# A change to a kernel

A Trainium2 kernel in raw Bass. Each change is traced through the code before it is run; then its result is given, and at the end why.

## The inputs

From the reference program:

~~~python
kernel_name = 'mk_gnn_ffn_d1_gnn_r8_8d9202'
~~~

The reference program's inputs, by name, type and shape:

~~~text
x: float32 [6250, 256]
src: int32 [206250]
dst: int32 [206250]
L0_gnn_W: float32 [256, 256]
L0_gnn_b: float32 [256]
L0_gnn_prelu_a: float32 [256]
L0_ffn_Wr: float32 [256, 8]
L0_ffn_br: float32 [8]
L0_ffn_W1: float32 [8, 256, 512]
L0_ffn_b1: float32 [8, 512]
L0_ffn_W2: float32 [8, 512, 256]
L0_ffn_b2: float32 [8, 256]
L0_ffn_gamma: float32 [256]
L0_ffn_beta: float32 [256]
~~~

## The kernel

This version passes the check below. Parts that the changes do not touch are left out, as marked.

~~~python
import itertools
from contextlib import ExitStack
import concourse.bass as bass
from concourse import mybir
ALU = mybir.AluOpType
ACT = mybir.ActivationFunctionType
AXX = mybir.AxisListType.X
F32 = mybir.dt.float32
F32R = mybir.dt.float32r
BF16 = mybir.dt.bfloat16
I32 = mybir.dt.int32
U32 = mybir.dt.uint32
ds = bass.ds
P = 128
# ... lines 15 to 22 left out
ROWS = GROUPS * CPG
STEPS = 4
SG = GROUPS // STEPS
SC = SG * CPG
PAIR = 2
SEGS = 12
SLOTS = 8
USED = 7
U = 9
# ... lines 32 to 40 stand in the diff
def padded_edges(E):
    return P * edge_columns(E) + max(P * U, P * GCH, edge_columns(E))
def gnn_ffn_kernel(nc, a, out, E):
    x, src, dst, pairs = a["x"], a["src"], a["dst"], a["pairs"]
    N, D = out.shape
    NX, _, F = a["W1"].shape
    T = -(-N // P)
    REST = N - (T - 1) * P
    KD, KF = D // P, F // P
# ... lines 50 to 56 left out
    WIN = [(lo * T, hi * T) for lo, hi in WINDOWS]
# ... lines 58 to 67 left out
    GT = 3
# ... lines 69 to 74 left out
    assert COUNT_AT + GROUPS == T
    assert FIX_ENDS[-1] == HELD and FIX_ENDS[HELD - 1] < FIRST
    ROOT = float(D) ** 0.5
    WARM = (12, 12, 8)
    CF = TOP_K * KF
# ... lines 80 to 93 stand in the diff
        return [m * GCH + j for j in range(lo, hi) if j < GCH]
    def followers(i, s):
        return [n + RING for n in chunks(i, s) if n + RING < NGATH * GCH] if i < ND else []
    assert T % 4 == 1 and T == NG * GT + 1 and NG % 2 == 0
    assert T * P << POS_BITS < 1 << 24 and COLS % SEGS == 0 and SEG <= 256 and SEGS * USED % SC == 0
    assert HSTEPS % 2 == 0 and STEPS % 2 == 0 and KEYS <= 512 and MID <= 256
    assert CUTS == (WINDOWS[0][0], WINDOWS[1][0], WINDOWS[0][1], WINDOWS[2][0], WINDOWS[1][1], WINDOWS[2][1]) and CUTS[0] == 0 and CUTS[-1] == GN
    x1_dram = nc.dram_tensor("x1_dram", (T * P, D), F32, kind="Internal").ap()
    h_table = nc.dram_tensor("h_table", (T * P, 2 * D), F32, kind="Internal").ap()
    with ExitStack() as ctx:
        def sb(name, shape, dt=F32):
            return ctx.enter_context(nc.sbuf_tensor(name, shape, dt))
        def sem(name):
            return ctx.enter_context(nc.semaphore(name))
# ... lines 108 to 114 left out
        ones = sb("ones", [P, P])
        zero = sb("zero", [P, P])
        dinv = sb("dinv", [P, T])
        eps = sb("eps", [P, 1])
        neg_half = sb("neg_half", [P, 1])
        bias_bc = sb("bias_bc", [P, D])
# ... lines 121 to 153 left out
        scale = sb("scale", [P, T])
        mvb = sb("mvb", [P, 2])
        mean = sb("mean", [P, T])
        sd = sb("sd", [P, T])
        sd1 = sb("sd1", [P, T])
        rstd = sb("rstd", [P, T])
        shift = sb("shift", [P, T])
        stats = sb("stats", [P, 6])
# ... lines 162 to 169 stand in the diff
        route = sb("route", [1, 12, NX])
        route_ix = sb("route_ix", [1, 8], U32)
        zmean = sb("zmean", [P, KD])
# ... lines 173 to 179 left out
        RING_AT = TAB_AT - RING * (2 * D + P) * WORD - 2 * GCH * 2 * WORD - 64
# ... lines 181 to 199 left out
        W = room("W", [P, KD, D + 1])
        below = room("below", [P, NCUT, ROWS])
        before = room("before", [T, NCUT, T])
# ... lines 203 to 270 left out
        banks = [ctx.enter_context(nc.psum_tensor(f"bank{i}", [P, 512], F32)) for i in range(8)]
        h_ps, turn_ps, deg = banks[0:2], banks[2:4], banks[4]
        cum_ps, off_ps, flag_ps = banks[5], banks[6], banks[7]
        adj_ps, acc, zsum, rt_ps = banks[0:SG], banks[4:6], banks[6], banks[7]
        first_ps = banks[4:7]
        acc_row = banks[6]
# ... lines 277 to 330 left out
        row_in = [sem(f"row_in{u}") for u in range(RING)]
# ... lines 332 to 340 left out
        bank_ready = sem("bank_ready")
# ... lines 342 to 351 stand in the diff
        zacc_clear = sem("zacc_clear")
        zsum_done = sem("zsum_done")
# ... lines 354 to 367 left out
        zsum_ready = sem("zsum_ready")
# ... lines 369 to 373 left out
        b1_ready = sem("b1_ready")
# ... lines 375 to 381 stand in the diff
        z_made = sem("z_made")
# ... lines 383 to 399 left out
        EPI = 8
# ... lines 401 to 406 left out
        def hold(eng, semaphore, value):
            eng.wait_ge(semaphore, value)
            if not isinstance(value, int):
                eng.sem_inc(held, 1)
        def tile_landed(d):
# ... lines 412 to 420 stand in the diff
            return tab[:, t, 0:D]
# ... lines 422 to 425 left out
        def tab_made(eng):
            eng.wait_ge(lo_made, T - HELD)
            eng.wait_ge(lo_fixed, HELD)
        def is_dense(eng):
            eng.wait_ge(flag_ready, 1)
            return eng.value_load(flag[0:1, 0:1], min_val=0, max_val=EDGES + CPG * T * ROWS + T) == 0
        def by_runs(eng):
            eng.wait_ge(runs_flag_ready, 1)
# ... lines 434 to 449 left out
        def _(sp):
# ... lines 451 to 461 left out
            def load_late():
                sp.dma_start(b1_rows[:, :], a["b1"].rearrange("e (k p) -> (e k) p", p=P)).then_inc(late_in, 16)
                for buf, name in ((gamma_bc, "gamma"), (beta_bc, "beta")):
                    sp.dma_start(buf[:, :], a[name].rearrange("(o n) -> o n", o=1).to_broadcast([P, D])).then_inc(late_in, 16)
            def load_list(m):
                at = sp.value_load(starts[0:1, GATHERED[m]:GATHERED[m] + 1], min_val=0, max_val=2 * EDGES)
                sp.dma_start(lists[:, m % 2, :, :], pairs.rearrange("e s -> (e s)")[ds(at, 2 * P * GCH)].rearrange("(p c s) -> p c s", c=GCH, s=2)).then_inc(list_in[m % 2], 16)
            with sp.If(is_dense(sp)):
                for lo, hi in TABLE_PARTS:
                    if lo < HELD:
                        sp.wait_ge(lo_fixed, hi)
                    else:
                        sp.wait_ge(lo_made, hi - HELD)
                    sp.dma_start(h_table[lo * P:hi * P, :].rearrange("(t p) d -> p t d", p=P), tab[:, lo:hi, :].bitcast(F32)).then_inc(h_kept, 16)
                sp.wait_ge(starts_ready, 1)
                tab_made(sp)
# ... lines 478 to 484 stand in the diff
                        sp.dma_start(xin[:, d % 2, :], x[(d + 2) * P:(d + 3) * P, :]).then_inc(tile_by_sp[d % 2], 16)
                    if d in GATHERED[:NGATH - 2]:
                        m = GATHERED.index(d)
                        sp.wait_ge(row_used, (m + 1) * GCH)
                        load_list(m + 2)
                    if d == GATHERED[-1]:
                        sp.wait_ge(row_used, NGATH * GCH)
                        load_late()
                for d in (T - 2, T - 1):
                    landed, value = x1_landed(d)
                    sp.wait_ge(landed, value)
                sp.sem_inc(x1_out, T)
# ... lines 497 to 528 left out
        def _(pool):
# ... lines 530 to 544 left out
            for buf, value in ((order[:, :], 0.0), (zero[:, :], 0.0), (before[:, :, :], 1.0),
                               (below[:, :, :], 1.0), (neg_half[:, :], -0.5)):
                g.memset(buf, value).then_inc(consts, 1)
# ... lines 548 to 552 left out
            for i, node in enumerate(CUTS):
                cols = below[:, i, :].rearrange("p (j g) -> p j g", j=CPG)
                g.affine_select(out=cols, in_=cols, compare_op=ALU.is_gt, fill=0.0, base=node,
# ... lines 556 to 578 stand in the diff
                    g.dma_start(x1f[:, k, :, :], x1_group(k, GT)).then_inc(x1_in[k], 16)
            with pool.If(is_dense(pool)):
                def load_edges(i):
                    k = i % 2
                    pool.wait_ge(raw_free, i + 1)
                    g.tensor_copy(edge_ix[k][:, :], starts[:, DENSE[i]:DENSE[i] + 1]).then_inc(edge_ix_ready, 1)
# ... lines 585 to 594 left out
                def gather(n):
                    m, c, u = n // GCH, n % GCH, n % RING
                    if n == 0:
                        pool.wait_ge(h_kept, 16 * len(TABLE_PARTS))
                    if c == 0:
                        pool.wait_ge(list_in[m % 2], m // 2 * 16 + 16)
                    if n >= RING:
                        pool.wait_ge(row_used, n - RING + 1)
                    g.indirect_dma_start(
                        out=row[:, u, :].bitcast(F32), out_offset=None, in_=h_table,
                        in_offset=bass.IndirectOffsetOnAxis(ap=lists[:, m % 2, c, 0:1], axis=0),
                        bounds_check=T * P - 1).then_inc(row_in[u], 16)
                def ends(i):
                    d = DENSE[i]
                    if i + 4 < ND:
# ... lines 610 to 631 stand in the diff
                            load_tile(d + 2, d % 2)
                        landed, value = x1_landed(d)
                        pool.wait_ge(landed, value)
# ... lines 635 to 641 left out
                add_loop(1)
# ... lines 643 to 648 stand in the diff
                for buf, pattern, m in ((gpos, [[RANGE, NRANGE]], COLS), (block_node, [[P, T]], 0), (batch_starts, [[BATCH, MAXB]], 0)):
# ... lines 650 to 652 left out
                def gathers(d, nodes):
                    load_tile(d, 0)
                    _, n, first = block_edges(pool, d)
                    with pool.Fori(0, n) as j:
                        b = first + j
                        for h, (lo, hi) in enumerate(PARTS):
                            pool.wait_ge(src_in[h], (b + 1) * 16)
                            for u in range(lo, hi):
                                hold(pool, slot_free, b * U + (u + 1))
                                g.indirect_dma_start(
# ... lines 663 to 669 stand in the diff
                with pool.Fori(0, T - 1) as d:
                    gathers(d, P)
                gathers(T - 1, REST)
                pool.wait_ge(acc_ready, T)
                pool.wait_ge(x1_out, T + 2)
                load_x1()
            def bc(row, n):
                return row[:, :].rearrange("p (o d) -> p o d", o=1).to_broadcast([P, n, D])
            def prepare(gr, k, n, ahead):
                hold(pool, done, gr * (2 * GT) + 2 * GT)
                hold(pool, z_made, gr * GT + n)
                g.tensor_tensor(zb[:, k, 0:n, :], zf[:, k, 0:n, :], bc(b2w, n), ALU.add).then_inc(prep, 1)
# ... lines 682 to 712 left out
        def _(dve):
# ... lines 714 to 895 left out
            def x1_sum(d, sums):
# ... lines 897 to 915 stand in the diff
                    landed, value = tile_landed(d)
                    dve.wait_ge(landed, value)
# ... lines 918 to 935 stand in the diff
                    source, target = raw[:, k, :, 0], raw[:, k, :, 1]
# ... lines 937 to 940 left out
                    v.scalar_tensor_tensor(out=place_row[:, :], in0=blk_i[:, :], scalar=float(-P), in1=source, op0=ALU.mult, op1=ALU.add).then_inc(decoded, 1)
                    v.scalar_tensor_tensor(out=wide[:, :], in0=target, scalar=float(T), in1=blk_i[:, :], op0=ALU.mult, op1=ALU.add).then_inc(decoded, 1)
                    dve.wait_ge(decoded, b * 4 + 4)
                    dve.sem_inc(raw_free, 1)
                    v.tensor_scalar(key_row[:, :], wide[:, :], first_key[:, DENSE[b]:DENSE[b] + 1], float(MID), ALU.add, ALU.min).then_inc(decoded, 1)
# ... lines 946 to 953 left out
                def key_rows(b, k, s, j):
                    lo, hi = WIN[j]
# ... lines 956 to 964 left out
                def hot_rows(i, s):
                    for n in chunks(i, s):
                        m, c, u = n // GCH, n % GCH, n % RING
                        if c == 0:
                            dve.wait_ge(list_in[m % 2], m // 2 * 16 + 16)
                            v.tensor_scalar(own_dst[:, :], lists[:, m % 2, :, 1], float(-P * GATHERED[m]), None, ALU.add).then_inc(own_dst_made, 1)
                            dve.wait_ge(own_dst_made, m + 1)
                        if n >= RING:
                            dve.wait_ge(row_used, n - RING + 1)
                        v.tensor_scalar(hot_row[:, u, :], iota[:, :], own_dst[:, c:c + 1], None, ALU.is_equal).then_inc(hot_row_made, 1)
                def rows_of(b):
                    k = b % 2
                    d = DENSE[b - 2]
                    beside = b > 2 and d - 1 in GATHERED
                    hot_step(b, k, 0)
                    if b + 1 < ND:
                        decode(b + 1)
# ... lines 982 to 988 stand in the diff
                    hot_rows(b - 1, 2)
                    hot_step(b, k, 2)
                    if beside:
                        x1_stats(d - 1, (d - 1) % 2, 0)
                    elif b > 1:
                        x1_sum(d, acc[k])
# ... lines 995 to 1001 stand in the diff
                among = pro[0]
# ... lines 1003 to 1005 left out
                for s in range(STEPS):
# ... lines 1007 to 1011 left out
                last_tiles(between)
# ... lines 1013 to 1038 stand in the diff
                last_tiles({})
                v.tensor_copy(ident_r[:, :], ident[:, :]).then_inc(consts, 1)
# ... lines 1041 to 1047 left out
                def over_blocks(r):
                    return r[:, :].rearrange("p (o g) -> p o g", o=1).to_broadcast(shape)
                node_b = block_node[:, :].rearrange("p (t o) -> p t o", o=1).to_broadcast(shape)
# ... lines 1051 to 1084 left out
                dve.sem_inc(table_ready, 1)
                with dve.Fori(0, T) as d:
                    _, n, first = block_edges(dve, d)
                    with dve.Fori(0, n) as j:
# ... lines 1089 to 1091 left out
                        v.tensor_scalar(dst_loc[:, :], dst_ix[:, :], block_node[:, ds(d, 1)], None, ALU.subtract).then_inc(loc_ready, 1)
                        dve.wait_ge(loc_ready, b + 1)
                        dve.sem_inc(dst_free, 1)
                        for u in range(U):
                            dve.wait_ge(slot_free, b * U + (u + 1))
# ... lines 1097 to 1105 stand in the diff
                ins.then_inc(rt, 1)
# ... lines 1107 to 1112 left out
            dve.wait_ge(zsum_ready, 1)
            rstep(v.tensor_scalar(zmean[:, :], zsum[:, 0:KD], 1.0 / N, None, ALU.mult))
            dve.wait_ge(rt_pe, 1)
            rstep(v.scalar_tensor_tensor(out=row(0), in0=rt_ps[0:1, 0:NX], scalar=-1.0, in1=br[:, :], op0=ALU.mult, op1=ALU.subtract))
# ... lines 1117 to 1227 left out
        @block.scalar
# ... lines 1229 to 1235 stand in the diff
            s.activation(sd1[:, 0:1], eps[:, :], ACT.Sqrt)
            act.wait_ge(rise_made, 1)
            s.activation(unused_rise[:, :], rise[:, :], ACT.Relu, scale=-1.0, accum_out=fall[:, :]).then_inc(fall_made, 1)
            def keep_xT(t):
# ... lines 1240 to 1242 left out
                s.copy(xT[t % 4], turn_ps[t % 2][:, 0:D]).then_inc(xT_kept, 1)
            def keep_h(t):
                act.wait_ge(h_made, t + 1)
                if t < HELD:
                    s.copy(y_tab[:, t, D - 1:2 * D], h_ps[t % 2][:, 0:D + 1]).then_inc(y_kept, 1)
# ... lines 1248 to 1257 left out
            def tile_step(t, then=None):
# ... lines 1259 to 1270 left out
                if t == ROOT_AT:
                    act.wait_ge(deg_kept, 1)
                    s.activation(sd[:, :], deg_sb[:, :], ACT.Sqrt, bias=ones[:, 0:1]).then_inc(root_made, 1)
                    act.wait_ge(root_in, 1)
                    s.activation(sd1[:, 0:FIRST], scale[:, 0:FIRST], ACT.Sqrt).then_inc(root_made, 1)
                if t == KEY_AT:
                    act.wait_ge(iota_made, 3)
                    s.copy(iota_key[:, :, :], iota_wide[:, :].rearrange("p (n o) -> p n o", o=1).to_broadcast([P, KEYS, PAIR])).then_inc(key_made, 1)
# ... lines 1279 to 1281 left out
                tile_step(t)
# ... lines 1283 to 1296 stand in the diff
                    s.copy(turned[:, k, :, :].rearrange("p v r -> p (v r)"), edge_ps).then_inc(turned_kept, 1)
                def keep_counts(b, k, s_):
                    for j in range(SG):
                        act.wait_ge(bank_ready, b * (STEPS * SG) + (s_ * SG + j + 1 + 2 * SG))
                        at = (s_ * SG + j) * GN
                        s.copy(adj[k][:, :].rearrange("p (q n) -> p q n", n=P)[:, :, at:at + GN],
                               adj_ps[j][:, 0:KEYS].rearrange("p (n q) -> p q n", q=T)).then_inc(bank_kept, 1)
                def keep_first(i):
                    act.wait_ge(bank_ready, i + 1 + 2 * SG)
                    s.copy(adj[0][:, :].rearrange("p (q n) -> p q n", n=P)[:, :, i * GN:(i + 1) * GN],
                           first_ps[i % 3][:, 0:KEYS].rearrange("p (n q) -> p q n", q=T)).then_inc(bank_kept, 1)
                def counts(b):
                    k = b % 2
                    d = DENSE[b - 2]
# ... lines 1311 to 1324 stand in the diff
                            deviation(d - 1)
# ... lines 1326 to 1328 left out
                keep_edges(1, 1)
# ... lines 1330 to 1345 stand in the diff
                             accum_out=route[0:1, 8, total_at:total_at + 1]).then_inc(rt_act, 1)
            def normalise_again(g, k, n, loaded, first=0):
# ... lines 1348 to 1350 left out
                for m in range(first, n):
                    t = g * GT + m
                    s.activation(zf[:, k, m, :], x1f[:, k, m, :], ACT.Identity, scale=rstd[:, ds(t, 1)], bias=shift[:, ds(t, 1)]).then_inc(z_made, 1)
            def keep_z(g, k, n):
                act.wait_ge(z_turned, g + 3)
                for q in range(KD):
                    s.copy(zTh[:, k, q, 0:n], zt_ps[q][:, 0:n]).then_inc(zh_kept, 1)
            def gelus(g, k, n, tiles):
                for c in tiles:
# ... lines 1360 to 1363 left out
                    s.activation(gh[:, k, c, 0:n], h1_ps[c % 4][:, 0:n], ACT.Gelu, bias=bias).then_inc(g_made, 1)
# ... lines 1365 to 1371 stand in the diff
            exponents(2, 10, 9, TOP_K, route[0:1, 9, 0:1], 6)
# ... lines 1373 to 1375 left out
            for k in range(TOP_K):
                act.wait_ge(w1_in[k], 16)
                s.copy(W1h[:, k, :, :], W1e[:, k, :, :]).then_inc(w_split, 1)
# ... lines 1379 to 1399 left out
        def _(pe):
            mm = nc.tensor.matmul
# ... lines 1402 to 1409 left out
            for q in range(KD):
                last = mm(cum_ps[:, 0:D], ones[:, :], W[:, q, 1:D + 1], start=(q == 0), stop=(q == KD - 1))
            last.then_inc(w_mean, 1)
            def turn_x(t):
# ... lines 1414 to 1418 left out
                for q in range(KD):
                    last = nc.tensor.transpose(turn_ps[t % 2][:, q * P:(q + 1) * P], xs[:, t, q * P:(q + 1) * P], ident[:, :])
                last.then_inc(x_turned, 1)
            def make_h(t):
# ... lines 1423 to 1427 left out
                for q in range(KD):
                    last = mm(h_ps[t % 2][:, 0:D + 1], xT[t % 4][:, q * P:(q + 1) * P], W[:, q, :], start=(q == 0), stop=(q == KD - 1))
# ... lines 1430 to 1444 left out
            with pe.If(by_runs(pe)):
                for c in range(RSTEPS):
                    k = c % 2
                    pe.wait_ge(ones_ready, c * 2 + 2)
                    for q in range(SC):
                        last = mm(deg[:, 0:T], hot_src[:, k, :, q], hot_run[k][:, q // PAIR, :, q % PAIR],
# ... lines 1451 to 1455 left out
            with pe.Else():
                pe.wait_ge(consts, N_CONSTS)
                mm(deg[:, 0:T], zero[:, :], zero[:, 0:T], start=True, stop=True)
                def count(c, k):
                    pe.wait_ge(ones_ready, c * 2 + 2)
                    for q in range(SC):
                        last = mm(deg[:, 0:T], hot_src[:, k, :, q], hot_blk[k][:, :, q], start=False, stop=True, skip_group_check=True)
# ... lines 1463 to 1476 left out
            for i in range(NCUT):
                last = mm(off_ps[0:ROWS, i * T:(i + 1) * T], below[:, i, :], deg_sb[:, :], start=False, stop=True, skip_group_check=True)
            last.then_inc(off_made, 1)
            tiles(at + 1, at + 4)
            pe.wait_ge(lost_made, 2)
            mm(flag_ps[0:1, 0:1], unsorted[:, :], ones[:, 0:1], start=True, stop=False)
            mm(flag_ps[0:1, 0:1], over_wide[:, :], ones[0:1, 0:1], start=False, stop=False)
            mm(flag_ps[0:1, 0:1], lost[:, :], ones[0:ROWS, 0:1], start=False, stop=True).then_inc(flag_made, 1)
            tiles(at + 4, SPLIT)
            pe.wait_ge(weights_in, N_WEIGHTS)
            def logits():
                pe.wait_ge(rt, 1)
# ... lines 1489 to 1494 stand in the diff
            pe.wait_ge(flag_ready, 1)
            with pe.If(is_dense(pe)):
                def turn_edges(b, first=False):
# ... lines 1498 to 1500 left out
                    for i, row in enumerate((place_row, key_row)):
                        last = mm(edge_ps[:, i * ROWS:(i + 1) * ROWS], row[:, :], order[:, :], start=True, stop=True)
                    last.then_inc(edges_turned, 1)
                def count_edges(b, s):
                    kk = s % 2
                    pe.wait_ge(hot_ready, b * ((1 + CPG) * STEPS) + (1 + CPG) * (s + 1))
                    for g in range(SG):
                        pe.wait_ge(bank_kept, b * (STEPS * SG) + (s * SG + g + 1))
                        for j, (lo, hi) in enumerate(WIN):
                            last = mm(adj_ps[g][:, lo:hi], hot_src[:, kk, :, j * SG + g], hot_win[kk][j][:, g // PAIR, :, g % PAIR],
                                      start=(j == 0), stop=True, skip_group_check=True)
                        last.then_inc(bank_ready, 1)
                def count_first(i):
# ... lines 1514 to 1517 left out
                    for j, (lo, hi) in enumerate(WIN):
                        last = mm(first_ps[i % 3][:, lo:hi], hot_src[:, s % 2, :, j * SG + g], hot_win[s % 2][j][:, g // PAIR, :, g % PAIR],
                                  start=(j == 0), stop=True, skip_group_check=True)
                    last.then_inc(bank_ready, 1)
                def add_rows(k, lo, hi):
                    for q in range(lo, hi):
                        last = mm(acc[k][:, :], adj[k][:, q * P:(q + 1) * P], tab[:, q, :], start=(q == 0), stop=(q == T - 1), skip_group_check=True)
                    if hi == T:
                        last.then_inc(acc_ready, 1)
                cuts = [T * s // STEPS for s in range(STEPS + 1)]
                def add_gathered(i, s):
                    m, lo, hi = items(i, s)
                    for j in range(lo, hi):
                        n = m * GCH + j
# ... lines 1532 to 1538 stand in the diff
                            mm(acc_row[:, :], hot_row[:, n % RING, :], row[:, n % RING, :], start=(j == 0), stop=False, skip_group_check=True).then_inc(row_used, 1)
                        else:
                            mm(acc_row[:, :], ident_r[:, :], tab[:, GATHERED[m], :], start=False, stop=True, skip_group_check=True).then_inc(acc_ready, 1)
                def window(i):
                    k = i % 2
                    for s in range(STEPS):
                        if i and i + 1 < ND:
                            count_edges(i + 1, s)
                        if s == 1 and i and i + 2 < ND:
                            turn_edges(i + 2)
# ... lines 1549 to 1557 stand in the diff
                                turn_edges(2)
# ... lines 1559 to 1566 left out
                for i in range(ND):
# ... lines 1568 to 1580 stand in the diff
                tiles(SPLIT, T)
# ... lines 1582 to 1584 left out
                for k in range(2):
                    last = nc.tensor.transpose(lim_ps[k][0:T, 0:P], lim[:, k, :], ident[:, :])
                last.then_inc(lim_turned, 1)
                pe.wait_ge(g_pro, G_SPAN)
                for k, (col, mat) in enumerate(((0, ident[0:T, 0:T]), (3, ident[0:T, 0:T]), (3, before[:, 0, :]))):
                    last = mm(table_ps[k], span[:, col:col + 1], mat, start=True, stop=True)
                last.then_inc(table_made, 1)
# ... lines 1592 to 1599 stand in the diff
                        for u in range(U):
                            pe.wait_ge(onehot_ready, b * U + (u + 1 + U))
                            pe.wait_ge(rows_in[u], (b + 1) * 16)
                            mm(acc[0][:, :], onehot[:, u, :], rows[:, u, :], start=False, stop=True, skip_group_check=True).then_inc(slot_free, 1)
# ... lines 1604 to 1612 stand in the diff
                pe.wait_ge(zh_kept, g * KD + KD)
                pe.wait_ge(zl_kept, g * KD + KD)
                for m in range(n):
                    for q in range(KD):
                        last = nc.tensor.transpose(zt_ps[q][:, m * P:(m + 1) * P], zf[:, k, m, q * P:(q + 1) * P], ident[:, :])
                last.then_inc(z_turned, 1)
            def hidden(g, k, n):
                pe.wait_ge(zl_kept, g * KD + 2 * KD)
                for e in range(TOP_K):
                    pe.wait_ge(w_split, e + 1)
                    for f in range(KF):
# ... lines 1624 to 1626 left out
                        for i, (w, z, q) in enumerate(terms):
                            if f == 0 and i == 2 * KD:
                                pe.wait_ge(rt, ROUTE_WTS + 1 + e)
                            last = mm(h1_ps[c % 4][:, 0:n], w[:, e, q, f * P:(f + 1) * P], z[:, k, q, 0:n],
                                      start=(i == 0), stop=(i == len(terms) - 1))
                        last.then_inc(h1_made, 1)
            def output(g, k, n, between=None):
                pe.wait_ge(rt, ROUTE_END)
                pe.wait_ge(gl_made, g * CF + (CF + 2))
                for m in range(n):
# ... lines 1637 to 1640 left out
                    for i, (x_, w, c) in enumerate(terms):
                        last = mm(y_ps[(k * GT + m) % 2][:, 0:D], x_[:, k, c, m * P:(m + 1) * P], w[:, c // KF, c % KF, :],
# ... lines 1643 to 1697 left out
~~~

## The check

Each version is built for the chip and then run in the instruction-level simulator with its race detector on. The run must end, and the outputs must be finite and agree with the reference within bounds. A version can fail by a data race, a semaphore race, a deadlock, NaN or inf, wrong values, a read of memory that it has not written, or a refusal by the build. The simulator fills memory that was never written with NaN and refuses most reads of bytes that still belong to an earlier tile.

## Change 1, to the kernel above

~~~diff
--- before.py
+++ after.py
@@ -32,9 +32,9 @@
 PARTS = ((0, 3), (3, 6), (6, 9))
 RANGE = 48
 GCH = 35
-GFROM, GSTEP = 10, 7
-GWIN = GSTEP - 2
-RING = 7
+GFROM, GSTEP = 5, 5
+GWIN = GSTEP - 1
+RING = 8
 def edge_columns(E):
     assert RANGE % (2 * SC) == 0
     return -(-(-(-E // P)) // RANGE) * RANGE
@@ -80,14 +80,15 @@
     GATHERED = list(range(GFROM, T - 3, GSTEP))
     DENSE = [d for d in range(T) if d not in GATHERED]
     ND, NGATH, ITEMS = len(DENSE), len(GATHERED), GCH + 1
-    BY_SP = 8
+    BY_SP = 4
     TABLE_PARTS = ((0, 8), (HELD, 32), (8, 16), (32, 40), (16, HELD), (40, T))
-    assert ND % 2 == 1 and DENSE[ND - 3:] == [T - 3, T - 2, T - 1] and BY_SP % 2 == 0 and GFROM - GWIN > 4
+    LAST = (ND - 1) % 2
+    assert DENSE[ND - 3:] == [T - 3, T - 2, T - 1] and BY_SP % 2 == 0 and GFROM > GWIN and GFROM >= BY_SP
     def items(i, s):
         for m, d in enumerate(GATHERED):
-            q = (DENSE[i] - (d - GWIN)) * STEPS + s
-            if 0 <= q < GWIN * STEPS:
-                return m, q * ITEMS // (GWIN * STEPS), (q + 1) * ITEMS // (GWIN * STEPS)
+            q = (i - DENSE.index(d + 1) + GWIN - 1) * STEPS + s
+            if 0 < q < GWIN * STEPS:
+                return m, (q - 1) * ITEMS // (GWIN * STEPS - 1), q * ITEMS // (GWIN * STEPS - 1)
         return 0, 0, 0
     def chunks(i, s):
         m, lo, hi = items(i, s)
@@ -162,8 +163,7 @@
         xin = sb("xin", [P, 2, D])
         x1 = sb("x1", [P, 2, D])
         zst = sb("zst", [P, 2, D])
-        low = sb("low", [P, D])
-        low_b = sb("low_b", [P, D])
+        shift_sum = sb("shift_sum", [P, 1])
         zacc = sb("zacc", [P, D])
         agg = sb("agg", [P, D])
         neg = sb("neg", [P, D])
@@ -342,10 +342,9 @@
         bank_kept = sem("bank_kept")
         loop_added = sem("loop_added")
         acc_ready = sem("acc_ready")
-        low_kept = sem("low_kept")
-        low_biased = sem("low_biased")
         epi = sem("epi")
         sd2_made = sem("sd2_made")
+        z_scaled = sem("z_scaled")
         tile_in = [sem(f"tile_in{k}") for k in range(2)]
         x1_stored = [sem(f"x1_stored{k}") for k in range(2)]
         x1_out = sem("x1_out")
@@ -375,7 +374,6 @@
         b2_in = [sem(f"b2_in{k}") for k in range(TOP_K)]
         x1b_first = sem("x1b_first")
         w2_in = [sem(f"w2_in{k}") for k in range(TOP_K)]
-        last_low = sem("last_low")
         w_split = sem("w_split")
         x1_in = [sem(f"x1_in{k}") for k in range(2)]
         shift_ready = sem("shift_ready")
@@ -412,9 +410,8 @@
             return (tile_by_sp[d % 2], (d - BY_SP) // 2 * 16 + 16) if d >= BY_SP else (tile_in[d % 2], d // 2 * 16 + 16)
         def x1_landed(d):
             return (x1_by_sp[d % 2], (d - BY_SP) // 2 * 16 + 16) if d >= BY_SP else (x1_stored[d % 2], d // 2 * 16 + 16)
-        def low_free(eng, d):
-            eng.wait_ge(low_kept, d + 3)
-            eng.wait_ge(epi, d * EPI + (2 * EPI + 1))
+        def sums_free(eng, d):
+            eng.wait_ge(epi, d * EPI + (2 * EPI + 2))
         def tile(buf, t):
             return buf[:, ds(t, 1), :].rearrange("p o d -> p (o d)")
         def high_part(t):
@@ -478,7 +475,7 @@
                 for m in range(2):
                     load_list(m)
                 for d in range(BY_SP - 2, T):
-                    sp.wait_ge(epi, d * EPI + (2 * EPI + 4))
+                    sp.wait_ge(epi, d * EPI + (2 * EPI + 5))
                     if d >= BY_SP:
                         sp.dma_start(x1_dram[d * P:(d + 1) * P, :], x1[:, d % 2, :]).then_inc(x1_by_sp[d % 2], 16)
                     if d + 2 < T:
@@ -556,23 +553,18 @@
                                 pattern=[[0, CPG], [GN, GROUPS]], channel_multiplier=-1).then_inc(consts, 1)
             def load_tile(d, k):
                 g.dma_start(xin[:, k, :], x[ds(d * P, P), :]).then_inc(tile_in[k], 16)
-            pool.sem_inc(low_biased, 1)
             pool.sem_inc(zsum_done, 2)
             g.memset(zacc[:, :], 0.0).then_inc(zacc_clear, 1)
             pool.wait_ge(zacc_clear, 1)
-            def add_bias(d):
-                hold(pool, low_kept, d + 3)
-                pool.wait_ge(epi, d * EPI + (EPI + 1))
-                g.tensor_tensor(low_b[:, :], low[:, :], bias_bc[:, :], ALU.add).then_inc(low_biased, 1)
             def store_x1(d, k):
-                hold(pool, epi, d * EPI + (2 * EPI + 4))
+                hold(pool, epi, d * EPI + (2 * EPI + 5))
                 g.dma_start(x1_dram[ds(d * P, P), :], x1[:, k, :]).then_inc(x1_stored[k], 16)
             def finish_x1(k, stored):
                 hold(pool, x1_stored[k], stored)
                 pool.sem_inc(x1_out, 1)
             def add_z(d, k, n):
                 hold(pool, zsum_done, d + 2)
-                pool.wait_ge(epi, d * EPI + 3 * EPI)
+                pool.wait_ge(z_scaled, d + 1)
                 g.tensor_tensor(zacc[0:n, :], zacc[0:n, :], zst[0:n, k, :], ALU.add).then_inc(zsum_done, 1)
             def load_x1():
                 for k in range(2):
@@ -610,22 +602,21 @@
                         load_edges(i + 4)
                     for n in followers(i, STEPS - 1):
                         gather(n)
-                    if d < T - 1:
-                        add_bias(d)
+                    beside = d - 1 in GATHERED
+                    for n in followers(i + 1, 0):
+                        gather(n)
                     if d:
-                        add_z(d - 1, (d - 1) % 2, P)
-                    for s in range(STEPS - 1):
+                        add_z(d - 1 - beside, (d - 1 - beside) % 2, P)
+                    for s in range(1, STEPS - 1):
                         for n in followers(i + 1, s):
                             gather(n)
-                    if d == GFROM - GWIN - 2:
+                    if beside:
+                        add_z(d - 1, (d - 1) % 2, P)
+                    if d == GFROM - GWIN - 1:
                         for n in range(RING):
                             gather(n)
-                    if d + 1 in GATHERED:
-                        add_bias(d + 1)
                     if i + 2 < ND:
                         add_loop(i + 2)
-                    if d + 1 in GATHERED:
-                        add_z(d, d % 2, P)
                     if d < BY_SP:
                         store_x1(d, d % 2)
                         if d + 2 < BY_SP:
@@ -643,6 +634,9 @@
                 for i in range(ND):
                     ends(i)
                 pool.wait_ge(acc_ready, T)
+                for d in (2 * GT - 2, 2 * GT - 1):
+                    landed, value = x1_landed(d)
+                    pool.wait_ge(landed, value)
                 load_x1()
             with pool.Else():
                 tab_made(pool)
@@ -663,7 +657,6 @@
                                     out=rows[:, u, :], out_offset=None, in_=h_table,
                                     in_offset=bass.IndirectOffsetOnAxis(ap=src_ix[h][:, u - lo:u - lo + 1], axis=0),
                                     bounds_check=T * P - 1).then_inc(rows_in[u], 16)
-                    add_bias(d)
                     store_x1(d, 0)
                     finish_x1(0, d * 16 + 16)
                     add_z(d, 0, nodes)
@@ -897,19 +890,20 @@
                 e = d * EPI + 2 * EPI
                 dve.wait_ge(epi, e)
                 dve.wait_ge(acc_ready, d + 1)
-                dve.wait_ge(low_biased, d + 2)
-                v.scalar_tensor_tensor(out=agg[:, :], in0=sums[:, 0:D], scalar=dinv[:, ds(d, 1)], in1=low_b[:, :],
+                v.scalar_tensor_tensor(out=neg[:, :], in0=sums[:, D:2 * D], scalar=dinv[:, ds(d, 1)], in1=bias_bc[:, :],
                                        op0=ALU.mult, op1=ALU.add).then_inc(epi, 1)
-                x1_slope(e)
-            def x1_slope(e):
                 dve.wait_ge(epi, e + 1)
+                v.scalar_tensor_tensor(out=agg[:, :], in0=sums[:, 0:D], scalar=dinv[:, ds(d, 1)], in1=neg[:, :],
+                                       op0=ALU.mult, op1=ALU.add).then_inc(epi, 1)
+                dve.wait_ge(epi, e + 2)
                 v.scalar_tensor_tensor(out=neg[:, :], in0=agg[:, :], scalar=0.0, in1=slope_bc[:, :], op0=ALU.min, op1=ALU.mult).then_inc(epi, 1)
-                dve.wait_ge(epi, e + 2)
+                dve.wait_ge(epi, e + 3)
                 v.scalar_tensor_tensor(out=agg[:, :], in0=agg[:, :], scalar=0.0, in1=neg[:, :], op0=ALU.max, op1=ALU.add).then_inc(epi, 1)
             def x1_stats(d, k, alone):
                 e = d * EPI + 2 * EPI
-                dve.wait_ge(epi, e + 3)
+                dve.wait_ge(epi, e + 4)
                 if alone:
+                    dve.wait_ge(z_scaled, d)
                     dve.wait_ge(tile_in[k], d * 16 + 16)
                     dve.wait_ge(x1_out, d + 2)
                 else:
@@ -918,18 +912,21 @@
                     if d >= 2:
                         landed, value = x1_landed(d - 2)
                         dve.wait_ge(landed, value)
+                        dve.wait_ge(z_scaled, d - 1)
                 v.tensor_tensor(x1[:, k, :], xin[:, k, :], agg[:, :], ALU.add).then_inc(epi, 1)
-                hold(dve, epi, e + 4)
+                hold(dve, epi, e + 5)
                 v.bn_stats(stats[:, :], x1[:, k, :]).then_inc(epi, 1)
-                hold(dve, epi, e + 5)
+                hold(dve, epi, e + 6)
                 v.bn_aggr(mvb[:, :], stats[:, :]).then_inc(epi, 1)
-            def x1_norm(d, k, alone):
-                e = d * EPI + 2 * EPI
+            def x1_norm(d):
                 hold(dve, sd2_made, d * 2 + 2)
                 v.reciprocal(rstd[:, ds(d, 1)], sd[:, 0:1]).then_inc(epi, 1)
-                dve.wait_ge(epi, e + 7)
-                dve.wait_ge(zsum_done, d + (1 + alone))
-                v.tensor_scalar(zst[:, k, :], x1[:, k, :], mvb[:, 0:1], rstd[:, ds(d, 1)], ALU.subtract, ALU.mult).then_inc(epi, 1)
+            def shifts(lo, hi, means):
+                dve.wait_ge(epi, (hi + 1) * EPI)
+                v.scalar_tensor_tensor(out=shift[:, lo:hi], in0=means, scalar=-1.0, in1=rstd[:, lo:hi], op0=ALU.mult, op1=ALU.mult).then_inc(shift_ready, 1)
+            def shift_total():
+                dve.wait_ge(shift_ready, 1)
+                v.tensor_reduce(shift_sum[:, :], shift[:, 0:T - 1], AXX, ALU.add).then_inc(shift_ready, 1)
             with dve.If(is_dense(dve)):
                 def decode(b):
                     k = b % 2
@@ -982,7 +979,7 @@
                     hot_rows(b - 1, 0)
                     hot_step(b, k, 1)
                     if b > 2:
-                        x1_norm(DENSE[b - 3], DENSE[b - 3] % 2, 0)
+                        x1_norm(DENSE[b - 3])
                     if beside:
                         x1_sum(d - 1, acc_row)
                     hot_rows(b - 1, 1)
@@ -995,7 +992,7 @@
                     hot_rows(b - 1, 3)
                     hot_step(b, k, 3)
                     if beside:
-                        x1_norm(d - 1, (d - 1) % 2, 0)
+                        x1_norm(d - 1)
                         x1_sum(d, acc[k])
                     if b > 1:
                         x1_stats(d, d % 2, 0)
@@ -1013,26 +1010,17 @@
                 v.tensor_copy(ident_r[:, :], ident[:, :]).then_inc(consts, 1)
                 for b in range(1, ND):
                     rows_of(b)
-                x1_norm(T - 3, 0, 0)
-                x1_sum(T - 2, acc[1])
-                x1_stats(T - 2, 1, 0)
-                x1_norm(T - 2, 1, 0)
-                e = (T - 1) * EPI + 2 * EPI
-                dve.wait_ge(epi, e)
-                dve.wait_ge(acc_ready, T)
-                v.scalar_tensor_tensor(out=neg[:, :], in0=acc[0][:, D:2 * D], scalar=dinv[:, T - 1:T], in1=bias_bc[:, :],
-                                       op0=ALU.mult, op1=ALU.add).then_inc(last_low, 1)
-                dve.wait_ge(last_low, 1)
-                v.scalar_tensor_tensor(out=agg[:, :], in0=acc[0][:, 0:D], scalar=dinv[:, T - 1:T], in1=neg[:, :],
-                                       op0=ALU.mult, op1=ALU.add).then_inc(epi, 1)
-                x1_slope(e)
-                x1_stats(T - 1, 0, 0)
+                x1_norm(T - 3)
+                x1_sum(T - 2, acc[1 - LAST])
+                x1_stats(T - 2, (T - 2) % 2, 0)
+                x1_norm(T - 2)
+                shifts(0, T - 1, mean[:, 0:T - 1])
+                shift_total()
+                x1_sum(T - 1, acc[LAST])
+                x1_stats(T - 1, (T - 1) % 2, 0)
                 dve.wait_ge(sd2_made, (T - 1) * 2 + 1)
                 v.reciprocal(rstd[:, T - 1:T], sd[:, 0:1]).then_inc(epi, 1)
-                dve.wait_ge(epi, e + 7)
-                dve.wait_ge(zsum_done, T)
-                v.tensor_scalar(zst[:, 0, :], x1[:, 0, :], mvb[:, 0:1], rstd[:, T - 1:T], ALU.subtract, ALU.mult).then_inc(epi, 1)
-                dve.wait_ge(sd2_made, (T - 1) * 2 + 2)
+                shifts(T - 1, T, mvb[:, 0:1])
             with dve.Else():
                 pro[0] = among
                 last_scales()
@@ -1097,9 +1085,10 @@
                             v.tensor_scalar(onehot[:, u, :], iota[:, :], dst_loc[:, u:u + 1], None, ALU.is_equal).then_inc(onehot_ready, 1)
                     x1_sum(d, acc[0])
                     x1_stats(d, 0, 1)
-                    x1_norm(d, 0, 1)
-            dve.wait_ge(epi, (T + 2) * EPI)
-            v.scalar_tensor_tensor(out=shift[:, :], in0=mean[:, :], scalar=-1.0, in1=rstd[:, :], op0=ALU.mult, op1=ALU.mult).then_inc(shift_ready, 1)
+                    x1_norm(d)
+                shifts(0, T - 1, mean[:, 0:T - 1])
+                shift_total()
+                shifts(T - 1, T, mean[:, T - 1:T])
             rs = [0]
             def rstep(ins):
                 rs[0] += 1
@@ -1229,7 +1218,6 @@
         def _(act):
             s = nc.scalar
             act.sem_inc(bank_kept, SG)
-            act.sem_inc(low_kept, 2)
             act.sem_inc(zh_kept, KD)
             act.sem_inc(g_made, 8)
             act.wait_ge(first_consts, N_FIRST)
@@ -1283,14 +1271,14 @@
             def last_tiles(between):
                 for t in range(SPLIT, T):
                     tile_step(t, between.get(t))
-            def keep_low(d, sums):
-                act.wait_ge(acc_ready, d + 1)
-                act.wait_ge(low_biased, d + 1)
-                s.activation(low[:, :], sums[:, D:2 * D], ACT.Copy, scale=dinv[:, ds(d, 1)]).then_inc(low_kept, 1)
             def deviation(d):
-                act.wait_ge(epi, d * EPI + (2 * EPI + 6))
+                act.wait_ge(epi, d * EPI + (2 * EPI + 7))
                 s.copy(mean[:, ds(d, 1)], mvb[:, 0:1]).then_inc(sd2_made, 1)
                 s.activation(sd[:, 0:1], mvb[:, 1:2], ACT.Sqrt, bias=eps[:, :]).then_inc(sd2_made, 1)
+            def scale_z(d, k, alone=0):
+                act.wait_ge(epi, d * EPI + 3 * EPI)
+                act.wait_ge(zsum_done, d + (1 + alone))
+                s.activation(zst[:, k, :], x1[:, k, :], ACT.Copy, scale=rstd[:, ds(d, 1)]).then_inc(z_scaled, 1)
             with act.If(is_dense(act)):
                 def keep_edges(b, k):
                     act.wait_ge(edges_turned, b + 2)
@@ -1311,14 +1299,12 @@
                     beside = b > 2 and d - 1 in GATHERED
                     if b > 2:
                         deviation(DENSE[b - 3])
-                    if beside:
-                        keep_low(d - 1, acc_row)
-                    elif b > 1:
-                        keep_low(d, acc[k])
                     for s_ in range(STEPS):
                         keep_counts(b, k, s_)
-                        if s_ == 0 and beside:
-                            keep_low(d, acc[k])
+                        if s_ == 0 and b > 2:
+                            scale_z(DENSE[b - 3], DENSE[b - 3] % 2)
+                        if s_ == 2 and beside:
+                            scale_z(d - 1, (d - 1) % 2)
                         if s_ == 1 and b + 1 < ND:
                             keep_edges(b + 1, 1 - k)
                         if s_ == 1 and beside:
@@ -1330,16 +1316,16 @@
                 for b in range(1, ND):
                     counts(b)
                 deviation(T - 3)
-                keep_low(T - 2, acc[1])
+                scale_z(T - 3, (T - 3) % 2)
                 deviation(T - 2)
-                act.wait_ge(epi, (T - 1) * EPI + (2 * EPI + 6))
+                scale_z(T - 2, (T - 2) % 2)
+                act.wait_ge(epi, (T - 1) * EPI + (2 * EPI + 7))
                 s.activation(sd[:, 0:1], mvb[:, 1:2], ACT.Sqrt, bias=eps[:, :]).then_inc(sd2_made, 1)
-                s.copy(mean[:, T - 1:T], mvb[:, 0:1]).then_inc(sd2_made, 1)
             with act.Else():
                 last_tiles({})
                 with act.Fori(0, T) as d:
-                    keep_low(d, acc[0])
                     deviation(d)
+                    scale_z(d, 0, 1)
             def exponents(i, out, in_, n, least, total_at):
                 act.wait_ge(rt, ROUTE_EXP[i])
                 s.activation(route[0:1, out, 0:n], route[0:1, in_, 0:n], ACT.Exp, bias=least, scale=-1.0,
@@ -1365,7 +1351,7 @@
                     act.wait_ge(gl_made, g * CF + (c + 1))
                     s.activation(gf[:, c % 2, 0:n], h1_ps[c % 4][:, 0:n], ACT.Gelu, bias=bias).then_inc(g_made, 1)
             exponents(0, 10, 0, NX, route[0:1, 8, 0:1], 1)
-            act.wait_ge(shift_ready, 1)
+            act.wait_ge(shift_ready, 3)
             normalise_again(0, 0, GT - 1, 16)
             exponents(1, 6, 5, NX, route[0:1, 8, 3:4], 4)
             normalise_again(0, 0, GT, 16, GT - 1)
@@ -1489,6 +1475,13 @@
                 for q in range(KD):
                     last = mm(rt_ps[0:1, 0:NX], zmean[:, q:q + 1], Wr[:, q, :], start=(q == 0), stop=(q == KD - 1))
                 last.then_inc(rt_pe, 1)
+            def zacc_sums():
+                mm(zsum[:, 0:KD], ones[:, :], shift_sum[:, :].to_broadcast([P, KD]), start=True, stop=True, skip_group_check=True)
+                for q in range(KD):
+                    mm(zsum[:, q:q + 1], zacc[:, q * P:(q + 1) * P], ones[:, 0:1], start=False, stop=True, skip_group_check=True)
+            def last_shift():
+                pe.wait_ge(shift_ready, 3)
+                mm(zsum[:, 0:KD], ones[0:REST, :], shift[0:REST, T - 1:T].to_broadcast([REST, KD]), start=False, stop=True, skip_group_check=True).then_inc(zsum_ready, 1)
             def stay_warm(n):
                 for _ in range(n):
                     mm(banks[2][:, :], hot_src[:, 0, :, 0], hot_key[:, 0, 0:512], start=True, stop=True)
@@ -1532,7 +1525,7 @@
                         if j == 0 and m == 0:
                             pe.wait_ge(consts, N_CONSTS + 1)
                         if j == 0 and m:
-                            low_free(pe, GATHERED[m - 1])
+                            sums_free(pe, GATHERED[m - 1])
                         if j < GCH:
                             pe.wait_ge(hot_row_made, n + 1)
                             pe.wait_ge(row_in[n % RING], n // RING * 16 + 16)
@@ -1549,9 +1542,9 @@
                         if s == 0:
                             pe.wait_ge(loop_added, i + 1)
                             if i > 1:
-                                low_free(pe, DENSE[i - 2])
+                                sums_free(pe, DENSE[i - 2])
+                        add_gathered(i, s)
                         add_rows(k, cuts[s], cuts[s + 1])
-                        add_gathered(i, s)
                         if i == 0:
                             count_edges(1, s)
                             if s == 1:
@@ -1568,13 +1561,12 @@
                     window(i)
                 stay_warm(WARM[0])
                 pe.wait_ge(zsum_done, T + 1)
-                mm(zsum[:, 0:KD], zero[:, :], zero[:, 0:KD], start=True, stop=True, skip_group_check=True)
-                for q in range(KD):
-                    mm(zsum[:, q:q + 1], zacc[:, q * P:(q + 1) * P], ones[:, 0:1], start=False, stop=True, skip_group_check=True)
+                pe.wait_ge(shift_ready, 2)
+                zacc_sums()
                 pe.wait_ge(epi, (T + 2) * EPI)
                 for q in range(KD):
-                    last = mm(zsum[:, q:q + 1], zst[0:REST, 0, q * P:(q + 1) * P], ones[0:REST, 0:1], start=False, stop=True, skip_group_check=True)
-                last.then_inc(zsum_ready, 1)
+                    mm(zsum[:, q:q + 1], x1[0:REST, (T - 1) % 2, q * P:(q + 1) * P], rstd[0:REST, T - 1:T], start=False, stop=True, skip_group_check=True)
+                last_shift()
                 logits()
                 stay_warm(WARM[1])
             with pe.Else():
@@ -1592,8 +1584,7 @@
                 pe.wait_ge(table_ready, 1)
                 with pe.Fori(0, T) as d:
                     _, n, first = block_edges(pe, d)
-                    pe.wait_ge(low_kept, d + 2)
-                    pe.wait_ge(epi, d * EPI + EPI + 1)
+                    pe.wait_ge(epi, d * EPI + EPI + 2)
                     mm(acc[0][:, :], ident_r[:, :], tile(tab, d), start=True, stop=True)
                     with pe.Fori(0, n) as j:
                         b = first + j
@@ -1604,9 +1595,9 @@
                     pe.wait_ge(slot_free, (first + n + 1) * U)
                     pe.sem_inc(acc_ready, 1)
                 pe.wait_ge(zsum_done, T + 2)
-                for q in range(KD):
-                    last = mm(zsum[:, q:q + 1], zacc[:, q * P:(q + 1) * P], ones[:, 0:1], start=True, stop=True)
-                last.then_inc(zsum_ready, 1)
+                pe.wait_ge(shift_ready, 2)
+                zacc_sums()
+                last_shift()
                 logits()
             def turn_z(g, k, n):
                 pe.wait_ge(z_made, g * GT + n)
~~~

### Trace

1. Hunks in order.
 - Constants: GFROM and GSTEP become 5, 5; GWIN 4; RING 8.
 - BY_SP 4, a new LAST, looser asserts, and a new `items` formula.
 - `low` and `low_b` go; `shift_sum` [P,1] comes in.
 - Semaphores `low_kept`, `low_biased`, `last_low` go; `z_scaled` comes in.
 - `low_free` becomes `sums_free`; SP and Pool waits on `epi` move from +4 to +5.
 - Pool loses `add_bias`, its order of gathers and `add_z` changes, and it gains waits before `load_x1`.
 - DVE: `x1_sum` takes both halves of the bank; `x1_norm` only makes `rstd`; `shifts` and `shift_total` are new; the tail is rewritten.
 - ACT: `keep_low` goes, `scale_z` comes in, and `shift_ready` is awaited at 3.
 - PE: `zacc_sums` and `last_shift` are new; `add_gathered` goes before `add_rows`.

2. Sizes. `T % 4 == 1`, T = 3·NG+1 with NG even, and a table part (40, T) fit T = 49; the old odd ND (43) also agrees. Now GATHERED = 5, 10, ..., 45 (nine tiles), ND = 40, LAST = 1. DENSE ends 46, 47, 48, and GFROM 5 exceeds GWIN and BY_SP, so the asserts hold.

3. Do gather windows collide? For d=5, `DENSE.index(6)` is 5, so i runs 2..5 with q = 1..15. For d=10 the index is 9, so i = 6..9. For d=45, i = 34..37. They are disjoint, and q=15 ends at 36 items. The last item signals `acc_ready` at s=3, and `add_gathered` now precedes `add_rows`, so tile 5 counts 6 before tile 6 counts 7. In order.

4. Are the accumulators freed? `sums_free` waits d·8+18. Tile d starts at 16+8d and its first two increments are the two PSUM reads, so 18+8d covers both. For m=1 the first item comes at i=6, s=1. DVE `rows_of(7)` does `x1_sum(5, acc_row)` before `hot_rows(6, 1)`, and item q=0 is skipped. PE needs only `hot_step(7, 1)` earlier. No cycle.

5. ACT order. `scale_z(4)` in `counts(7)` after s_=0 needs `x1_norm(4)`, which DVE issues after `hot_step(7,1)`. `scale_z(5)` after s_=2 needs `x1_norm(5)`, after `hot_step(7,3)`. PE's count at step 3 needs banks kept at step 2, which precede that wait on ACT. `deviation(5)` sits after s_=1 and waits on `x1_stats(5)`, after `hot_step(7,2)`. These make progress.

6. Slot reuse. `scale_z` writes zst[k] after `zsum_done` d+1, which is 2 initial plus additions 0..d-2, so the old tenant is read. `x1_stats(d)` waits `z_scaled` ≥ d-1, so `scale_z(d-2)` has read x1[k]. Pool's `add_z` runs 4 and 5 in the ends of tile 6, then 6 in those of tile 7, and finally 47. The total is T+1 = 50, which PE awaits before it writes zsum in bank 6, the bank of `acc_row`. That covers the last `acc_row` read.

7. Stores. Pool stores 0..3 and waits each. SP stores from 4. `load_x1` reads tiles 0..5, and the new waits for 4 and 5 ask for `x1_by_sp` at 16 each. A store of tile 6 is issued only after `x1_stats(6)` has waited for tile 4, so no mixed increments meet those waits.

8. Ring space. One more slot adds (2·256+128)·4 = 2560 bytes against 2048 freed; the overlay's definition is left out, so no total can be formed. The first gathers now come at d=0 rather than d=3, after `load_edges(4)` and `h_kept`; which earlier buffers the ring overlays is left out too.

9. Does `epi` still count 8 per tile? `x1_sum` gives 4 (neg, agg, neg, agg), `x1_stats` 3, and `x1_norm` or the tail reciprocal 1. Yes. `dve.wait_ge(epi, e)` with e = 16 for d = 0 must be passable before any tile, so the base is 16. PE's `pe.wait_ge(epi, (T + 2) * EPI)` for all T tiles agrees. Tile d is finished at (d+3)·8, the value `scale_z` awaits.

10. Is `shifts` guarded by that count? It says `dve.wait_ge(epi, (hi + 1) * EPI)` and reads `rstd[:, lo:hi]`. The last tile read is hi-1, finished at (hi+2)·8. With hi = T-1 = 48 the wait asks for 392, but `rstd[:, 47]` is finished at 400. The instruction just before is `x1_norm(T - 2)`, whose reciprocal writes `rstd[:, 47]` and takes `epi` from 399 to 400. Seven earlier increments of tile 47 already put `epi` past 392, so the wait holds nothing.

11. Could another line close it? `x1_norm` itself waits `sd2_made`, which orders `mean[:, 47]` and `sd` before the reciprocal, not the reciprocal before the next read. No wait stands between the two DVE instructions. The Trainium skill's VectorE page states that the drain between Vector instructions does not make a same-engine read-after-write safe without a semaphore or an intervening op. The removed code had the needed waits: `dve.wait_ge(epi, e + 7)` after the reciprocal, and `(T + 2) * EPI` before the single shift.

12. The same happens again with `shifts(T - 1, T, mvb[:, 0:1])`: it waits for 400, while the preceding reciprocal of `rstd[:, T-1:T]` finishes at 408. The runtime-loop branch repeats it after its loop: `shifts(0, T - 1)` happens to be covered at 392 only for tiles up to 46, but 47 is one whole tile back and tile 48's chain has waited on it, so only the final `shifts(T - 1, T)` is exposed there.

13. Remaining operands. `x1_sum` has one PSUM input per instruction. `zacc_sums` waits `shift_ready` ≥ 2, after `shift_sum` is written, and `last_shift` waits 3. PE reads x1[(T-1)%2] and `rstd` after 408. These close.

14. Forecast: the ring layout stays unseen, but the unordered read of `rstd` right behind its reciprocal is present in either branch on every schedule, since the semaphore is past the awaited value before the writer issues. A race detector that follows semaphores should report that data race first.

Verdict before the run: it fails with a data race (chance of passing: 7 in 100).

### Result

The version failed with a data race.

~~~text
RaceCondition: Single-core race (core 0)
READ(rstd) without proper synchronization with prior op WRITE(rstd) which is DVE instruction #1692, but this READ is only synchronized with DVE instructions through #1691.
Prior Instruction I-6129 : DVE Reciprocal wait:S[sd2_made]>=96 out=[dt.float32@rstd_set+47:[[49, 128], [1, 1]]] in=[dt.float32@sd_set:[[49, 128], [1, 1]]]  update:S[epi]++1
Current Instruction I-6131 : DVE TensorScalarPtr wait:S[epi]>=392 out=[dt.float32@shift_set:[[49, 128], [1, 48]]] in=[dt.float32@mean_set:[[49, 128], [1, 48]], -1, dt.float32@rstd_set:[[49, 128], [1, 48]]] op0=AluOpType.mult reverse0=False op1=AluOpType.mult reverse1=False apply_transpose=False is_tensor_scalar_addr=False is_scalar_tensor_tensor=True is_tensor_tensor_scan=False negate_second_output=False  update:S[shift_ready]++1
~~~

## Trying a fix

Steps 10 and 11 found it. The message's writer is the reciprocal of `rstd` column 47, ordered by `sd2_made` >= 96; the reader is `shifts(0, T - 1, ...)`, reading 48 columns behind `epi` >= 392. The missing increment is 400. Step 12's last-column call has the same short count, 400 for 408.

~~~diff
--- before.py
+++ after.py
@@ -923,5 +923,5 @@
                 v.reciprocal(rstd[:, ds(d, 1)], sd[:, 0:1]).then_inc(epi, 1)
             def shifts(lo, hi, means):
-                dve.wait_ge(epi, (hi + 1) * EPI)
+                dve.wait_ge(epi, (hi + 2) * EPI)
                 v.scalar_tensor_tensor(out=shift[:, lo:hi], in0=means, scalar=-1.0, in1=rstd[:, lo:hi], op0=ALU.mult, op1=ALU.mult).then_inc(shift_ready, 1)
             def shift_total():
~~~

The wait becomes 400 for columns 0 to 47 and 408 for column 48. Those are the values reached by the reciprocals that write the last column read, and both are issued earlier on DVE in either branch, so no deadlock comes in and no count or space changes. What remains is a hidden fault after this point, in `shift_total`, `zacc_sums`, `last_shift` or the runtime-loop branch; their printed waits agree, so a pass is likely. Chance of passing: 84 in 100.

The patched version passed the check.

The run confirms that 400 and 408 order each shift behind the reciprocal of the last tile it reads, in the simulator only, since the patched version was not run on a chip. The patch cures the fault and gives up no part of the change. It mends both dense calls in one line, though no run tested the last call alone.

## Why change 1 failed

The Trainium skill's VectorE page gives the rule: the drain does not make a same-engine read-after-write safe without a semaphore or an intervening op; stale reads were measured on trn2. Before the change, the single shift over all columns waited for `(T + 2) * EPI`. The reciprocal and the shift are adjacent Vector ops, so a chip is exposed too; whether this operand would come back stale is not run.

The trace in hindsight. Steps 10 and 11 decided it, and their arithmetic holds on a recount.

Step 12 is right that the runtime-loop branch covers column 47, but false in "only the final `shifts(T - 1, T)` is exposed there". In that branch `shifts(0, T - 1, ...)` and `shift_total()` stand between the last call and tile 48's reciprocal. `shift_total` waits for `shift_ready`, which the first shift raises after that reciprocal in the same in-order queue, so nothing is exposed there.

Step 14's "present in either branch" is therefore false too. In the dense branch the last call directly follows its reciprocal and its exposure stands; the patched version closes it with 408.

Step 8 rested on left-out overlay lines; the patched version, which keeps the same ring, settles that doubt for the simulator.

To carry over. When a read over a range of tiles is gated by a running count, put the last tile's index into the count formula, base included, and compare it with the awaited value, above all when the last writer is the preceding Vector instruction.
